# A change to a kernel

A Trainium2 kernel in Tile for eight cores. Each change is traced through the code before it is run; then its result is given, and at the end why.

## The inputs

From the reference program:

~~~python
kernel_name = 'mk_conv_preact_d1_conv_nchw256_r2_33fb9d'
_drawn_inputs = setup_float32
def setup_float32(seed: int=0):
    np.random.seed(seed)
    _w = jnp.asarray
    def _rec_inputs():
        import jax
        import jax.numpy as jnp
        _gk = jax.random.key(0)
        x = -0.0003929 + 0.9999 * jax.random.normal(jax.random.fold_in(_gk, 1), (32, 128, 32, 32), jnp.float32)
        return x
    x = _rec_inputs()
    def _L0_conv_setup():
        import jax, jax.numpy as jnp
        import numpy as np
        KERNEL = 3
        PAD = KERNEL // 2
        def cal_wfft_ortho(weight, n, cout, cin):
            nf = n // 2 + 1
            vfft = jnp.fft.rfft2(weight, s=(n, n), norm='ortho')
            vfft = jnp.transpose(vfft, (2, 3, 0, 1))
            vH = jnp.conj(jnp.swapaxes(vfft, -1, -2))
            wfft = vH @ vfft
            perturb_ratio = 1e-05
            eps = jnp.mean(jnp.diagonal(wfft, axis1=-2, axis2=-1), axis=-1) * perturb_ratio
            m = wfft.shape[-1]
            wfft = wfft + eps[..., None, None] * jnp.eye(m, dtype=wfft.dtype)
            N = vfft.shape[-2]
            I = jnp.eye(N, dtype=wfft.dtype)
            ortho = I - 2.0 * (vfft @ jnp.linalg.solve(wfft, vH))
            ortho = ortho[:, :, :cout, :cin]
            return ortho.reshape(n * nf, cout, cin)
        key = jax.random.key(0)
        k1, k2, k3 = jax.random.split(key, 3)
        B, C, H = (32, 128, 32)
        x = jax.random.normal(k1, (B, C, H, H), dtype=jnp.float32)
        weight = jax.random.normal(k2, (C, C - 1, KERNEL, KERNEL), dtype=jnp.float32) * 0.05
        bias = jax.random.normal(k3, (C,), dtype=jnp.float32) * 0.01
        return {'x': x, 'weight': weight, 'bias': bias}
    _L0_conv_all = _L0_conv_setup()
    _L0_conv_in = {k: v for k, v in _L0_conv_all.items() if k in ('weight', 'bias')}
    del _L0_conv_all
    return {'x': x, 'L0_conv_weight': _L0_conv_in['weight'], 'L0_conv_bias': _L0_conv_in['bias']}
def setup_float32(seed=0):
    import zlib
    import numpy as np
    out = dict(_drawn_inputs(seed))
    spreads = {}
    factors = {}
    for name, (base, spread) in spreads.items():
        noise = np.random.default_rng([zlib.crc32(name.encode()), seed]).standard_normal(out[name].shape)
        drawn = base * np.exp(spread * noise) if base else spread * noise
        out[name] = jnp.asarray(drawn.astype(out[name].dtype))
    for name, factor in factors.items():
        out[name] = (out[name] * factor).astype(out[name].dtype)
    return out
def setup_inputs():
    return {k: jnp.asarray(v).astype(jnp.bfloat16) for k, v in setup_float32(0).items()}
~~~

## The kernel

This version passes the check below.

~~~python
import contextlib
import numpy as np
import ml_dtypes
import concourse.bass as bass
from concourse import mybir
from concourse.libnrt import (
    PhysicalAddress,
    get_dma_mask_from_physical,
    logical_to_physical_core_id,
)
from concourse.kernels.custom_comms.mesh import (
    tile_mesh_alltoall_device,
    tile_mesh_einops_device,
)
F32 = mybir.dt.float32
BF = mybir.dt.bfloat16
OP = mybir.AluOpType
ACT = mybir.ActivationFunctionType
AX = mybir.AxisListType
NF = 34
NS = 19
G = 4
NL = NS * G
GROUPS = [list(range(8))]
SCHED = {mybir.EngineType.PE, mybir.EngineType.Activation, mybir.EngineType.DVE}
def input_shard_spec():
    return {"x": (("core_a", "core_b", "hbm"), None, None, None)}
def _freqs():
    fr = []
    for kw in range(18):
        for kh in range(18 if kw in (0, 17) else NF):
            fr.append((kh, kw))
    return fr
def _tables():
    fr = _freqs()
    n = len(fr)
    e = np.arange(8 * NL)
    kh = np.array([fr[i % n][0] for i in e], np.float64)
    kw = np.array([fr[i % n][1] for i in e], np.float64)
    wt = np.where(np.isin(kh, (0, 17)) & np.isin(kw, (0, 17)), 1.0, 2.0)
    wt = np.where(e < n, wt, 0.0)
    h, w = np.meshgrid(np.arange(32) - 15.5, np.arange(32) - 15.5, indexing="ij")
    h, w = h.ravel(), w.ravel()
    ph = 2 * np.pi * (kh[:, None] * h + kw[:, None] * w) / NF
    fwd = np.stack([np.cos(ph), -np.sin(ph)], 1)
    fwd = fwd.reshape(8, NL, 2, 8, 128).transpose(4, 3, 0, 2, 1)
    order = [list(range(128 * q, min(128 * q + 128, 8 * NL))) for q in range(5)]
    inv = np.zeros((128, 2, 5, 512))
    for q, rows in enumerate(order):
        for c, fn in enumerate((np.sin, np.cos)):
            inv[: len(rows), c, q] = (fn(ph) * (2.0 * wt / (NF * NF))[:, None])[rows, 0:512]
    disp = [(0, 0)] + [(a, b) for a in range(-2, 3) for b in range(-2, 3) if a > 0 or (a == 0 and b > 0)]
    epsa = np.zeros((13, 5, 128))
    for i, (a, b) in enumerate(disp):
        e = np.cos(2 * np.pi * ((kh * a + kw * b) % NF) / NF) * (2 if i else 1)
        for q, rows in enumerate(order):
            epsa[i, q, : len(rows)] = e[rows]
    lane = np.zeros((8, 58, 128))
    epst = np.zeros((8, 13, 128))
    for r in range(8):
        for g in range(G):
            for s in range(32):
                f = r * NL + g * NS + (s if s < NS else 0)
                for i, (a, b) in enumerate(disp):
                    p = 2 * np.pi * ((kh[f] * a + kw[f] * b) % NF) / NF
                    lane[r, i, 32 * g + s] = np.cos(p)
                    epst[r, i, 32 * g + s] = np.cos(p) * (2 if i else 1)
                    if i:
                        lane[r, 12 + i, 32 * g + s] = np.cos(p)
                        lane[r, 32 + i, 32 * g + s] = -np.sin(p)
                        lane[r, 44 + i, 32 * g + s] = np.sin(p)
    bf = ml_dtypes.bfloat16
    return (
        np.ascontiguousarray(fwd).astype(bf),
        np.ascontiguousarray(inv).astype(bf),
        lane.astype(np.float32),
        epst.astype(np.float32),
        epsa.astype(np.float32),
        disp,
    )
def kernel(tc, ins, outs):
    nc = tc.nc
    x, wgt, bias, out = ins["x"], ins["L0_conv_weight"], ins["L0_conv_bias"], outs[0]
    bf = ml_dtypes.bfloat16
    fwd_np, inv_np, lane_np, eps_np, epsa_np, disp = _tables()
    epsa_d = nc.inline_tensor(epsa_np, name="t_epsa")
    fwd_d = nc.inline_tensor(fwd_np, name="t_fwd")
    inv_d = nc.inline_tensor(inv_np, name="t_inv")
    lane_d = nc.inline_tensor(lane_np, name="t_lane")
    eps_d = nc.inline_tensor(eps_np, name="t_eps")
    id_f_d = nc.inline_tensor(np.eye(128, dtype=np.float32), name="t_idf")
    nid_d = nc.inline_tensor(-np.eye(128, dtype=np.float32), name="t_nid")
    id_b_d = nc.inline_tensor(np.eye(128).astype(bf), name="t_idb")
    grp_np = (np.arange(128)[:, None] // 4 == np.arange(128)[None, :] // 4).astype(np.float32) / 4
    grp_d = nc.inline_tensor(grp_np, name="t_grp")
    J = np.zeros((32, 32))
    J[:16, 16:] = -np.eye(16)
    J[16:, :16] = np.eye(16)
    JT = np.kron(np.eye(4), J.T).astype(np.float32)
    jt_d = nc.inline_tensor(JT, name="t_jt")
    eye16 = np.concatenate([np.eye(16), np.zeros((16, 16))], 0)
    eye_np = np.ascontiguousarray(np.broadcast_to(np.tile(eye16, (4, 1))[:, None, :], (128, NS, 16))).astype(bf)
    eye_d = nc.inline_tensor(eye_np, name="t_eye")
    c_dram = nc.dram_tensor("c_scr", [128, 25, 128], F32)
    g_dram = nc.dram_tensor("g_scr", [8, 16, 2, G, NS, 32], BF)
    u_dram = nc.dram_tensor("u_scr", [128, 4096], BF)
    pid = nc.sync.partition_id()
    off = {}
    cur = 0
    def lay(name, size):
        nonlocal cur
        off[name] = cur
        cur += (size + 31) // 32 * 32
    lay("Y0", NL * 112 * 4)
    lay("YS0", NL * 32 * 4)
    lay("YS1", NL * 32 * 4)
    lay("YSb0", NL * 32 * 2)
    lay("YSb1", NL * 32 * 2)
    lay("Z0", NL * 128 * 2)
    lay("MTbd", NS * 128 * 4)
    lay("AM", G * NS * 16 * 4)
    lay("MTb", NS * 128 * 2)
    lay("Mtmp", 48 * 32 * 4)
    lay("Gk", 8 * NS * 32 * 2)
    lay("C", 16 * 112 * 4)
    lay("W", 2 * 16 * 32 * 4)
    lay("T0", 2 * 15 * 16 * 4)
    lay("T1", 2 * 15 * 16 * 4)
    lay("T2", 2 * 15 * 16 * 4 + 256)
    lay("Tt", NS * 160 * 2)
    lay("small", 640)
    lay("X", 60544)
    X = off["X"]
    with (
        tc.sbuf_pool(name="cst", bufs=1) as cst,
        tc.sbuf_pool(name="big", bufs=1) as pool,
        tc.psum_pool(name="pcr", bufs=3) as pcr,
        tc.psum_pool(name="pss", bufs=1) as pss,
        tc.psum_pool(name="pbg", bufs=2) as pbg,
    ):
        idb = cst.tile([128, 128], BF, name="idb")
        jt = cst.tile([128, 128], F32, name="jt")
        lane = cst.tile([58, 128], F32, name="lane")
        epst = cst.tile([13, 128], F32, name="epst")
        eps_f = cst.tile([128, 5], F32, name="eps_f")
        eye = cst.tile([128, NS, 16], BF, name="eye")
        def t(name, shape, dt, o):
            return pool.tile(shape, dt, name=name, tag="%s_%d" % (name, o), offset=o)
        def pc(shape, dt=F32, name="pc"):
            return pcr.tile(shape, dt, name=name, tag="pc")
        def pb(shape, dt=F32, name="pb"):
            return pbg.tile(shape, dt, name=name, tag="pb")
        wn = t("wn", [128, 127, 9], BF, off["Y0"])
        nc.sync.dma_start(out=wn[:], in_=wgt[:, :, :, :].rearrange("i j a b -> i j (a b)"))
        nc.scalar.dma_start(out=idb[:], in_=id_b_d[:, :])
        nid = cst.tile([128, 128], F32, name="nid")
        nc.scalar.dma_start(out=nid[:], in_=nid_d[:, :])
        nc.sync.dma_start(out=lane[:], in_=lane_d[bass.ds(pid, 1), :, :].rearrange("o d l -> (o d) l"))
        nc.sync.dma_start(out=epst[:], in_=eps_d[bass.ds(pid, 1), :, :].rearrange("o d l -> (o d) l"))
        nc.scalar.dma_start(out=jt[:], in_=jt_d[:, :])
        wT = t("wT", [127, 9, 128], BF, off["Y0"] + 2304)
        for a in range(0, 9, 3):
            ps = pb([127, 3, 128], BF, name="pw")
            for j in range(3):
                nc.tensor.transpose(ps[:, j, :], wn[:, :, a + j], idb[:])
            (nc.scalar.copy if a == 3 else nc.vector.tensor_copy)(wT[:, a : a + 3, :], ps[:])
        SK = t("SK", [128, 25, 128], F32, off["Y0"] + 8192)
        dtmp = t("dtmp", [128, 13, 128], F32, off["Y0"] + 8192 + 12800)
        dg = cst.tile([128, 13], F32, name="dg")
        ones = cst.tile([128, 1], F32, name="ones")
        nc.gpsimd.memset(ones[:], -1e-5 / 127.0)
        taps = [(a, b) for a in range(3) for b in range(3)]
        disp = disp + [(-a, -b) for a, b in disp[1:]]
        for lo, hi in ((0, 8), (8, 13), (13, 21), (21, 25)):
            ps = pb([128, 8, 128], name="pk")
            m = hi - lo
            for n_, d in enumerate(disp[lo:hi]):
                pr = [
                    (taps.index(p), taps.index(q))
                    for p in taps
                    for q in taps
                    if (p[0] - q[0], p[1] - q[1]) == d
                ]
                for j, (p, q) in enumerate(pr):
                    nc.tensor.matmul(
                        ps[:, n_, :], lhsT=wT[:, p, :], rhs=wT[:, q, :], start=j == 0, stop=j == len(pr) - 1
                    )
            nc.scalar.copy(SK[:, lo:hi, :], ps[:, :m, :])
            if lo < 13:
                nc.vector.tensor_mul(dtmp[:, lo:hi], SK[:, lo:hi, :], nid[:].unsqueeze(1).to_broadcast([128, m, 128]))
                nc.vector.reduce_sum(dg[:, lo:hi], dtmp[:, lo:hi], axis=AX.X)
        trc = pc([13, 1])
        nc.tensor.matmul(trc[:], lhsT=dg[:], rhs=ones[:], start=True, stop=True)
        trs = cst.tile([13, 1], F32, name="trs")
        nc.vector.tensor_copy(trs[:], trc[:])
        epr = pc([1, 128])
        nc.tensor.matmul(epr[:], lhsT=trs[:], rhs=epst[:], start=True, stop=True)
        erow = cst.tile([1, 128], F32, name="erow")
        nc.vector.tensor_copy(erow[:], epr[:])
        nc.scalar.dma_start(out=lane[25:26, :], in_=erow[:])
        epsa = t("epsa", [13, 640], F32, off["T0"])
        nc.sync.dma_start(out=epsa[:], in_=epsa_d[:, :, :].rearrange("i q p -> i (q p)"))
        epp = pc([128, 5])
        for i in range(5):
            nc.tensor.matmul(epp[:, i : i + 1], lhsT=epsa[:, 128 * i : 128 * i + 128], rhs=trs[:], start=True, stop=True)
        nc.vector.tensor_copy(eps_f[:], epp[:])
        nidb = cst.tile([128, 128], BF, name="nidb")
        nc.gpsimd.tensor_copy(nidb[:], nid[:])
        hidb = cst.tile([128, 128], BF, name="hidb")
        nc.gpsimd.tensor_scalar_mul(hidb[:], nid[:], -0.5)
        jtb = cst.tile([128, 128], BF, name="jtb")
        nc.gpsimd.tensor_copy(jtb[:], jt[:])
        side = []
        def acopy(out, in_):
            side.append(nc.scalar.copy(out, in_))
            return side[-1]
        def aneg(out, in_):
            side.append(nc.scalar.mul(out, in_, -1.0))
            return side[-1]
        at_off = {
            0: X,
            1: X + 16512,
            2: X + 30976,
            3: X + 43392,
            4: X,
            5: X + 8320,
            6: off["C"] + 2048,
            7: X + 14592,
        }
        At, As, Ct = {}, {}, {}
        def load_C(k):
            Jk = 128 - 16 * k
            Ct[k] = C = t("C%d" % k, [58, 16, Jk], F32, off["YS0"] if k == 0 else off["C"] + (4096 if k == 5 else 0))
            i = slice(16 * k, 16 * k + 16)
            nc.scalar.dma_start(out=C[25:26], in_=id_f_d[i, 16 * k :].rearrange("(o i) j -> o i j", o=1))
            src = c_dram[i, :, 16 * k :]
            nc.sync.dma_start(out=C[0:25], in_=src.rearrange("i d j -> d i j"))
            nc.sync.dma_start(out=C[32:57], in_=src.rearrange("i d j -> d i j"))
            As[k] = t("At%d" % k, [128, Jk + 1, 32], F32, at_off[k])
            At[k] = As[k][:, 0:Jk, :]
        def gen_A(k):
            C, Jk = Ct[k], 128 - 16 * k
            for j0 in range(0, Jk, 32):
                jn = min(32, Jk - j0)
                ps = pb([128, 2, 16, 32], name="psa")
                for v, r in ((0, slice(0, 26)), (1, slice(32, 57))):
                    mm = nc.tensor.matmul(
                        ps[:, v, :, 0:jn],
                        lhsT=lane[r],
                        rhs=C[r, :, j0 : j0 + jn],
                        start=True,
                        stop=True,
                        tile_position=(32 * v, 0),
                    )
                acopy(
                    As[k][:, j0 + 1 : j0 + 1 + jn, :].rearrange("p j (c i) -> p c i j", c=2),
                    ps[:, :, :, 0:jn],
                )
            return mm
        def flip_A(k, b):
            if b < 8 - k:
                nc.vector.transpose(As[k][:, 16 * b : 16 * b + 16, :], As[k][:, 16 * b + 1 : 16 * b + 17, :])
        def leaf_w():
            W = t("W", [128, 2, 16, 32], F32, off["W"])
            nc.gpsimd.memset(W[:, :, :, 16:32], 0.0)
            nc.gpsimd.memset(W[:, 0, :, :].rearrange("p i j -> p (i j)")[:, 16:512:33], 1.0)
            return W
        def bc(v, n, w):
            return v.to_broadcast([128, 2, n, w])
        fin_ = {}
        def newton(e, W, lo, hi, k):
            dv, r, rr, tt = (fin_[n] for n in ("dv", "r", "rr", "tt"))
            wd = W[:, 0].rearrange("p i j -> p (i j)")[:, 33 * lo : 33 * (hi - 1) + 1 : 33]
            i = slice(lo, hi)
            if e is nc.gpsimd:
                e.tensor_mul(rr[:, i], r[:, i], wd)
                e.tensor_mul(rr[:, i], rr[:, i], r[:, i])
                e.tensor_scalar(rr[:, i], rr[:, i], 0.5, 1.5, op0=OP.mult, op1=OP.add)
                e.tensor_mul(tt[:, i], rr[:, i], r[:, i])
                return
            e.tensor_mul(rr[:, i], r[:, i], wd)
            yield
            e.scalar_tensor_tensor(out=rr[:, i], in0=rr[:, i], scalar=0.5, in1=r[:, i], op0=OP.mult, op1=OP.mult)
            yield
            e.scalar_tensor_tensor(out=tt[:, i], in0=rr[:, i], scalar=1.5, in1=r[:, i], op0=OP.add, op1=OP.mult)
            yield
        R1 = 10
        def planes(e, W, lo, hi):
            MP, tt = fin_["MP"], fin_["tt"]
            tb = tt[:, lo:hi].unsqueeze(2).to_broadcast([128, hi - lo, 16])
            for pl in (0, 1):
                e.tensor_mul(MP[:, lo:hi, pl, :], tb, W[:, 1 - pl, lo:hi, 16:32])
        def leaf(k, W):
            dt = F32 if k < 7 else BF
            fin_["dv"] = dv = t("dv", [128, 16], F32, off["small"])
            fin_["r"] = t("r", [128, 16], F32, off["small"] + 64)
            fin_["tt"] = t("tt", [128, 16], F32, off["small"] + 128)
            fin_["rr"] = t("rr", [128, 16], F32, off["small"] + 192)
            for p in range(16):
                n = 15 - p
                if p == R1:
                    fin_["MP"] = MP = t("MP", [128, 16, 4, 16], dt, off["T0"])
                    nc.scalar.activation(fin_["r"][:, 0:R1], dv[:, 0:R1], ACT.Sqrt, scale=-1.0)
                    list(newton(nc.gpsimd, W, 0, R1, k))
                    planes(nc.gpsimd, W, 0, R1)
                    nc.scalar.mul(MP[:, 0:R1, 2:4, :], MP[:, 0:R1, 0:2, :], -1.0)
                if n == 0:
                    fin_["end"] = nc.vector.reciprocal(dv[:, p : p + 1], W[:, 0, p, p : p + 1])
                    break
                w = 16
                T0 = t("T0", [128, 2, n, w], F32, off["T0"] if p < R1 else off["T0"] + 4096 + 0)
                T1 = t("T1", [128, 2, n, w], F32, off["T1"] if p < R1 else off["T0"] + 4096 + 640)
                T2 = t("T2", [128, 2, n, w], F32, off["T2"] if p < R1 else off["T0"] + 4096 + 1280)
                row = W[:, :, p, p + 1 : p + 1 + w].unsqueeze(2)
                cr = W[:, 0, p + 1 : 16, p].unsqueeze(2).to_broadcast([128, n, w])
                ci = bc(W[:, 1, p + 1 : 16, p].unsqueeze(1).unsqueeze(3), n, w)
                nc.vector.tensor_mul(T0[:, 0], row[:, 0].to_broadcast([128, n, w]), cr)
                nc.vector.reciprocal(dv[:, p : p + 1], W[:, 0, p, p : p + 1])
                nc.vector.tensor_mul(T1[:], bc(row, n, w), ci)
                nc.vector.tensor_mul(T0[:, 1], row[:, 1].to_broadcast([128, n, w]), cr)
                nc.vector.tensor_sub(T2[:, 0], T1[:, 1], T0[:, 0])
                nc.vector.scalar_tensor_tensor(out=T2[:, 1], in0=T0[:, 1], scalar=-1.0, in1=T1[:, 0], op0=OP.mult, op1=OP.subtract)
                for c in (0, 1):
                    sub = W[:, c, p + 1 : 16, p + 1 : p + 1 + w]
                    nc.vector.scalar_tensor_tensor(out=sub, in0=T2[:, c], scalar=dv[:, p : p + 1], in1=sub, op0=OP.mult, op1=OP.add)
            return dv
        def tr_M(Mtmp, blk, st, lo, hi):
            return nc.vector.transpose(
                Mtmp[:, 16 * blk + lo : 16 * blk + hi, :],
                fin_["MP"][:, lo:hi, st : st + 2, :].rearrange("p i c j -> p i (c j)"),
            )
        def finish(k, W, dv):
            MP = fin_["MP"]
            Mtmp = t("Mtmp", [128, 48, 32], F32 if k < 7 else BF, off["Mtmp"])
            nc.scalar.activation(fin_["r"][:, R1:], dv[:, R1:], ACT.Sqrt, scale=-1.0)
            st = newton(nc.vector, W, R1, 16, k)
            with tc.issue_after(fin_["end"].ins):
                tr_M(Mtmp, 2, 0, 0, R1)
            next(st)
            tr_M(Mtmp, 1, 1, 0, R1)
            next(st)
            next(st)
            planes(nc.vector, W, R1, 16)
            nc.vector.tensor_scalar_mul(MP[:, R1:, 2:4, :], MP[:, R1:, 0:2, :], -1.0)
            tr_M(Mtmp, 2, 0, R1, 16)
            return Mtmp, tr_M(Mtmp, 1, 1, R1, 16)
        MTbd = t("MTbd", [128, NS, G, 32], F32, off["MTbd"])
        MTb = t("MTb", [128, NS, G, 32], BF, off["MTb"])
        nc.gpsimd.memset(MTbd[:], 0.0)
        nc.gpsimd.memset(MTb[:].rearrange("p s q c -> p (s q c)").bitcast(F32), 0.0)
        AM = t("AM", [128, G, NS, 16], F32, off["AM"])
        nc.gpsimd.memset(AM[:], 0.0)
        def spread_M(Mtmp, dst, e):
            for g in range(G):
                src = Mtmp[32 * g : 32 * g + 32, 16:48, 0:NS].rearrange("p c s -> p s c")
                (nc.gpsimd.tensor_copy if g == 3 else e)(dst[32 * g : 32 * g + 32, :, g, :], src)
        Y, YS, YSb, Z = {}, {}, {}, {}
        psS = pss.tile([128, 16, 32], F32, name="psS", tag="psS")
        def chunks(k):
            return [c for c in range(2) if k > 4 * c]
        def alloc_chunk(c):
            if c == 0:
                Y[0] = t("Y0", [128, G, NS, 112], F32, off["Y0"])
            else:
                Y[1] = t("Y1", [128, G, NS, 48], F32, X + 16768)
            for g in range(G):
                nc.gpsimd.memset(Y[c][:, g], 0.0)
        def ycols(c, k, k1=8):
            b = 16 + 64 * c
            return slice(16 * k - b, 16 * k1 - b)
        def rounds(N):
            nb, s0, res = 512 // N, 0, []
            while s0 < NS:
                m = min(2 * nb, NS - s0)
                h = (m + 1) // 2
                res.append((s0, h, m - h))
                s0 += m
            return res
        def views(ps, s0, h, h2, N):
            if h == h2:
                return [(ps[:, 0:2, 0 : h * N].rearrange("p b (s j) -> p b s j", j=N), s0, s0 + 2 * h)]
            res = [(ps[:, 0:1, 0 : h * N].rearrange("p b (s j) -> p b s j", j=N), s0, s0 + h)]
            if h2:
                res.append((ps[:, 1:2, 0 : h2 * N].rearrange("p b (s j) -> p b s j", j=N), s0 + h, s0 + h + h2))
            return res
        def bank(ps, s0, h, h2, N):
            for b, lo, m in ((0, s0, h), (1, s0 + h, h2)):
                if m:
                    yield lo, lo + m, ps[:, b, 0 : m * N].rearrange("p (s j) -> p s j", j=N)
        thirds = [(0, 8), (8, 16), (16, 19)]
        def turn(c, ps, s0, s1, e):
            nc.tensor.matmul(ps[:], lhsT=jt[:], rhs=YS[c][:, :, s0:s1, 0, :], start=True, stop=True)
            return e(YS[c][:, :, s0:s1, 1, :], ps[:])
        def prep_YS(k):
            for c in chunks(k):
                YS[c] = t("YS%d" % c, [128, G, NS, 2, 16], F32, off["YS%d" % c])
                if k == 4 * c + 1:
                    nc.gpsimd.memset(YS[c][:], 0.0)
                    continue
                nc.gpsimd.tensor_copy(YS[c][:, :, :, 0, :], Y[c][:, :, :, ycols(c, k, k + 1)])
                for s0, s1 in thirds:
                    turn(c, pc([128, G, s1 - s0, 16]), s0, s1, acopy)
        def crit(k, Mtmp):
            c = k // 4
            P = slice(32 * (k % 4), 32 * (k % 4) + 32)
            last = {}
            quarters = [list(range(q, NS, 4)) for q in range(G)]
            def factor_mm(ps, cols):
                for tq in range(5):
                    for q in range(G):
                        s = 4 * tq + q
                        if s < NS:
                            nc.tensor.matmul(
                                ps[q // 2][32 * q : 32 * q + 32, tq],
                                lhsT=Mtmp[:, cols, s],
                                rhs=AM[:, :, s, :],
                                start=True,
                                stop=True,
                                tile_position=(0, 32 * q),
                            )
            def evac(v, q, ps):
                m = len(quarters[q])
                return (nc.scalar.copy if q >= 2 else nc.vector.tensor_copy)(
                    YS[c][P, :, q::4, v, :], ps[q // 2][32 * q : 32 * q + 32, 0:m].rearrange("p t g j -> p g t j")
                )
            psM = [pc([128, 5, G, 16], name="psm") for _ in range(2)]
            factor_mm(psM, slice(16, 48))
            tr_M(Mtmp, 0, 2, 0, 16)
            flips = ([(k + 1, b) for b in range(7 - k)] if k < 4 else []) + ([(k + 2, b) for b in range(6 - k)] if 3 <= k < 6 else [])
            flips = flips[::-1]
            def flip(n):
                for _ in range(min(n, len(flips))):
                    flip_A(*flips.pop())
            flip(1)
            psJ = pb([128, 2, 512], name="psj")
            psJ = [psJ[:, h, 0 : 5 * G * 16].rearrange("p (t g j) -> p t g j", t=5, g=G) for h in range(2)]
            factor_mm(psJ, slice(0, 32))
            for q in (0, 2, 1, 3):
                evac(0, q, psM)
            ns = NS if k else 32
            nc.tensor.matmul(psS[:, :, 0:ns], lhsT=nid[:], rhs=At[k + 1][:, 0:16, 0:ns], start=True, stop=False)
            for q in (0, 2, 1, 3):
                i = evac(1, q, psJ)
            last["act"] = i
            flip(3)
            for q in (0, 2, 1, 3):
                for s in quarters[q]:
                    for g in range(G):
                        last["pe"] = nc.tensor.matmul(
                            psS[32 * g : 32 * g + 32, :, s],
                            lhsT=YS[c][:, g, s],
                            rhs=YS[c][:, g, s, 0, :],
                            start=False,
                            stop=s == 15,
                            tile_position=(0, 32 * g),
                        )
            flip(9)
            W = leaf_w()
            nc.vector.transpose(W[:, :, :, 0:16].rearrange("p c i j -> p j (c i)"), psS[:])
            return W, last
        def cast_YS(k):
            for cc in chunks(k):
                YSb[cc] = t("YSb%d" % cc, [128, G, NS, 32], BF, off["YSb%d" % cc])
                nc.gpsimd.tensor_copy(YSb[cc][:], YS[cc][:].rearrange("p g s c i -> p g s (c i)"))
        def seed_T(k):
            if k % 4:
                c = k // 4
                P = slice(32 * (k % 4), 32 * (k % 4) + 32)
                nc.gpsimd.tensor_copy(
                    YSb[c][P].rearrange("p g s i -> p (g s) i"),
                    nidb[P, P].unsqueeze(1).to_broadcast([32, NL, 32]),
                )
                for g in range(G):
                    nc.gpsimd.tensor_copy(Z[c][P, g, :, 32:64], Gk[32 * g : 32 * g + 32, k])
        def rest_Y(k, Mtmp):
            Jr = 128 - 16 * (k + 2)
            c = k // 4
            P = slice(32 * (k % 4), 32 * (k % 4) + 32)
            for s0, h, h2 in rounds(Jr):
                ps = pb([128, 2, 512], name="psy")
                for lo, hi, v in bank(ps, s0, h, h2, Jr):
                    for s in range(lo, hi):
                        for g in range(G):
                            nc.tensor.matmul(
                                v[32 * g : 32 * g + 32, s - lo, :],
                                lhsT=MTbd[:, s, g, :],
                                rhs=At[k][:, 32:, s],
                                start=True,
                                stop=True,
                                tile_position=(0, 32 * g),
                            )
                for v, lo, hi in views(ps, s0, h, h2, Jr):
                    for g in range(G):
                        nb = v.shape[1]
                        acopy(
                            Y[c][P, g, lo:hi, ycols(c, k + 2)].rearrange("p (b s) j -> p b s j", b=nb),
                            v[32 * g : 32 * g + 32],
                        )
        def rest_S(k):
            schur(k + 1, k // 4, 1)
            for g in range(G):
                Pg = slice(32 * g, 32 * g + 32)
                nc.gpsimd.tensor_copy(AM[Pg, g], At[k + 1][Pg, 16:32, 0:NS].rearrange("p j s -> p s j"))
        def schur(m, cc, b0):
            N = 128 - 16 * (m + b0)
            j = slice(16 * b0, 128 - 16 * m)
            for s0, h, h2 in rounds(N):
                ps = pb([128, 2, 512], name="pss")
                for lo, hi, v in bank(ps, s0, h, h2, N):
                    nc.tensor.matmul(v, lhsT=nid[:], rhs=At[m][:, j, lo:hi].rearrange("p j s -> p s j"), start=True, stop=False)
                    for s in range(lo, hi):
                        for g in range(G):
                            nc.tensor.matmul(
                                v[32 * g : 32 * g + 32, s - lo, :],
                                lhsT=YS[cc][:, g, s],
                                rhs=Y[cc][:, g, s, ycols(cc, m + b0)],
                                start=False,
                                stop=s == hi - 1,
                                tile_position=(0, 32 * g),
                            )
                for v, lo, hi in views(ps, s0, h, h2, N):
                    aneg(At[m][:, j, lo:hi].rearrange("p j (b s) -> p b s j", b=v.shape[1]), v)
        Tts = {}
        def aux_T(k):
            N = 32 + 16 * k
            c = k // 4
            if k % 4 == 0:
                wd = 128 if c == 0 else 192
                Z[c] = t("Z%d" % c, [128, G, NS, wd], BF, off["Z0"] if c == 0 else X + 31360)
                for g in range(G):
                    for s0, s1 in ((0, 10), (10, NS)):
                        nc.gpsimd.memset(Z[c][:, g, s0:s1].rearrange("p s j -> p (s j)").bitcast(F32), 0.0)
            Tts[k] = Tt = t("Tt", [128, NS, N + 16], BF, off["Tt"])
            nc.gpsimd.tensor_copy(Tt[:, :, N : N + 16], eye[:])
            if k == 0:
                nc.gpsimd.tensor_copy(Tt[:, :, 0:32], Gk[:, 0])
            else:
                ch = chunks(k)[::-1]
                for s0, h, h2 in rounds(N):
                    ps = pb([128, 2, 512], name="pst")
                    for lo, hi, v in bank(ps, s0, h, h2, N):
                        for s in range(lo, hi):
                            for ci, cc in enumerate(ch):
                                n = min(N, 96) if cc == 0 else N
                                for g in range(G):
                                    nc.tensor.matmul(
                                        v[32 * g : 32 * g + 32, s - lo, 0:n],
                                        lhsT=YSb[cc][:, g, s, :],
                                        rhs=Z[cc][:, g, s, 32 : 32 + n],
                                        start=ci == 0,
                                        stop=ci == len(ch) - 1 and k != 4,
                                        tile_position=(0, 32 * g),
                                    )
                            if k == 4:
                                nc.tensor.matmul(v[:, s - lo, 0:32], lhsT=nidb[:], rhs=Gk[:, k, s], start=False, stop=True)
                    for v, lo, hi in views(ps, s0, h, h2, N):
                        aneg(Tt[:, lo:hi, 0:N].rearrange("p (b s) j -> p b s j", b=v.shape[1]), v)
        def aux_Z(k, Mtmp):
            Tt = Tts[k]
            c = k // 4
            P = slice(32 * (k % 4), 32 * (k % 4) + 32)
            N2 = 48 + 16 * k
            for s0, h, h2 in rounds(N2):
                ps = pb([128, 2, 512], name="psz")
                for lo, hi, v in bank(ps, s0, h, h2, N2):
                    for s in range(lo, hi):
                        nc.tensor.matmul(v[:, s - lo, :], lhsT=MTb[:, s].rearrange("p q c -> p (q c)"), rhs=Tt[:, s, :], start=True, stop=True)
                for v, lo, hi in views(ps, s0, h, h2, N2):
                    for g in range(G):
                        acopy(
                            Z[c][P, g, lo:hi, 32 : 32 + N2].rearrange("p (b s) j -> p b s j", b=v.shape[1]),
                            v[32 * g : 32 * g + 32],
                        )
            if k in (3, 6):
                K = 128 if k == 3 else 96
                for s0 in range(0, NS, 4):
                    s1 = min(NS, s0 + 4)
                    ps = pc([128, G, s1 - s0, 32])
                    nc.tensor.matmul(ps[0:K], lhsT=jtb[0:K, 0:K], rhs=Z[c][0:K, :, s0:s1, 32:64], start=True, stop=True)
                    acopy(Z[c][0:K, :, s0:s1, 0:32], ps[0:K])
        nc.sync.dma_start(out=c_dram[0:16, :, :], in_=SK[0:16])
        load_C(0)
        nc.scalar.dma_start(out=c_dram[16:128, :, :], in_=SK[16:128])
        W = leaf_w()
        mmA = gen_A(0)
        nc.vector.tensor_scalar_mul(W[:, :, :, 0:16].rearrange("p c i j -> p j c i"), As[0][:, 1:17, :].rearrange("p j (c i) -> p j c i", c=2), -1.0)
        for b in range(8):
            flip_A(0, b)
        for g in range(G):
            Pg = slice(32 * g, 32 * g + 32)
            nc.scalar.copy(AM[Pg, g], At[0][Pg, 16:32, 0:NS].rearrange("p j s -> p s j"))
        alloc_chunk(0)
        M = {0: finish(0, W, leaf(0, W))[0]}
        fin = None
        xb = t("xb", [128, 4, 1024], BF, X + 30976)
        nc.scalar.dma_start(out=xb[:], in_=x[:, :, :, :].rearrange("b c h w -> c b (h w)"))
        grp = t("grp", [128, 128], F32, off["Tt"])
        nc.scalar.dma_start(out=grp[:], in_=grp_d[:, :])
        nc.scalar.dma_start(out=eye[:], in_=eye_d[:, :, :])
        bsb = cst.tile([128, 1], BF, name="bsb")
        nc.scalar.dma_start(out=bsb[:], in_=bias[:].rearrange("(c o) -> c o", o=1))
        Ef = t("Ef", [128, 8, 8, 2, NL], BF, off["Z0"])
        nc.scalar.dma_start(out=Ef[:], in_=fwd_d[:, :, :, :, :])
        st = cst.tile([128, 4, 2], F32, name="st")
        bst = cst.tile([128, 2, nc.vector.BN_STATS_DIM], F32, name="bst")
        mv = cst.tile([128, 4, 2], F32, name="mv")
        m2 = cst.tile([128, 4], F32, name="m2")
        for b in range(4):
            for h in range(2):
                nc.vector.bn_stats(bst[:, h, :], xb[:, b, 512 * h : 512 * h + 512])
            nc.vector.bn_aggr(mv[:, b, :], bst[:])
        nc.vector.tensor_mul(m2[:], mv[:, :, 0], mv[:, :, 0])
        nc.vector.tensor_copy(st[:, :, 0], mv[:, :, 0])
        nc.vector.tensor_add(st[:, :, 1], mv[:, :, 1], m2[:])
        gps = pc([128, 4, 2])
        nc.tensor.matmul(gps[:], lhsT=grp[:], rhs=st[:], start=True, stop=True)
        gm = cst.tile([128, 4], F32, name="gm")
        gv = cst.tile([128, 4], F32, name="gv")
        rs = cst.tile([128, 4], F32, name="rs")
        gb_ = cst.tile([128, 4], F32, name="gb_")
        s1 = cst.tile([128, 4], F32, name="s1")
        b1 = cst.tile([128, 4], F32, name="b1")
        nc.vector.tensor_copy(gm[:], gps[:, :, 0])
        nc.vector.tensor_mul(m2[:], gm[:], gm[:])
        nc.vector.tensor_sub(gv[:], gps[:, :, 1], m2[:])
        nc.vector.tensor_scalar(gv[:], gv[:], 0.0, 1e-5, op0=OP.max, op1=OP.add)
        nc.scalar.activation(gv[:], gv[:], ACT.Sqrt)
        nc.vector.reciprocal(rs[:], gv[:])
        nc.vector.scalar_tensor_tensor(out=gb_[:], in0=gm[:], scalar=-1.0, in1=rs[:], op0=OP.mult, op1=OP.mult)
        nc.vector.tensor_scalar(s1[:], rs[:], -1.0, 1.0, op0=OP.mult, op1=OP.add)
        nc.vector.scalar_tensor_tensor(out=b1[:], in0=gb_[:], scalar=-1.0, in1=bsb[:].to_broadcast([128, 4]), op0=OP.mult, op1=OP.add)
        gbf = t("gbf", [128, 4, 1024], BF, off["Gk"])
        for b in range(4):
            nc.gpsimd.tensor_scalar(gbf[:, b, :], xb[:, b, :], rs[:, b : b + 1], gb_[:, b : b + 1], op0=OP.mult, op1=OP.add)
        u0 = t("u0", [128, 4, 1024], BF, off["YS1"])
        for b in range(4):
            nc.gpsimd.tensor_scalar(u0[:, b, :], xb[:, b, :], s1[:, b : b + 1], b1[:, b : b + 1], op0=OP.mult, op1=OP.add)
        u1 = t("u1", [128, 4, 2, 512], BF, off["Z0"])
        for b in range(4):
            nc.gpsimd.tensor_add(u1[:, b, 0], u0[:, b, 0:512], u0[:, b, 1023:511:-1])
            nc.gpsimd.tensor_sub(u1[:, b, 1], u0[:, b, 0:512], u0[:, b, 1023:511:-1])
        nc.sync.dma_start(out=u_dram[:, :], in_=u1[:].rearrange("p b c s -> p (b c s)"))
        with tc.issue_after(mmA.ins):
            gT = t("gT", [128, 8, 4, 128], BF, X + 39168)
            for b in range(4):
                for h in range(2):
                    ps = pc([128, 4, 128], BF)
                    for j in range(4):
                        sc = 4 * h + j
                        nc.tensor.transpose(ps[:, j, :], gbf[:, b, 128 * sc : 128 * sc + 128], idb[:])
                    nc.scalar.copy(gT[:, 4 * h : 4 * h + 4, b, :], ps[:])
            Gh = t("Gh", [128, 8, 2 * NL, 4], BF, X + 47360)
            for b in range(4):
                for r0 in range(0, 8, 3):
                    rn = min(3, 8 - r0)
                    ps = pc([128, rn, 2 * NL])
                    for sc in range(8):
                        nc.tensor.matmul(
                            ps[:],
                            lhsT=gT[:, sc, b, :],
                            rhs=Ef[:, sc, r0 : r0 + rn].rearrange("p r c f -> p r (c f)"),
                            start=sc == 0,
                            stop=sc == 7,
                        )
                    nc.scalar.copy(Gh[:, r0 : r0 + rn, :, b], ps[:])
        Gr = t("Gr", [128, 8, 2 * NL * 4], BF, off["Z0"])
        tile_mesh_alltoall_device(
            tc, Gr[:], Gh[:].rearrange("p r f b -> p r (f b)"), replica_groups=GROUPS
        )
        Go = t("Go", [128, 2 * NL, 8, 4], BF, off["YS1"])
        nc.gpsimd.tensor_copy(Go[:], Gr[:].rearrange("p r (f b) -> p f r b", b=4))
        for k in range(8):
            nc.sync.dma_start(
                out=g_dram[k].rearrange("i c g s b -> i (c g s b)"),
                in_=Go[16 * k : 16 * k + 16].rearrange("p f r b -> p (f r b)"),
            )
        Gk = t("Gk", [128, 8, NS, 32], BF, off["Gk"])
        for g in range(G):
            for c in range(2):
                nc.sync.dma_start(
                    out=Gk[32 * g + 16 * c : 32 * g + 16 * c + 16],
                    in_=g_dram[:, :, c, g, :, :].rearrange("k i s b -> i k s b"),
                )
        load_C(1)
        gen_A(1)
        prep_YS(1)
        for k in range(7):
            if k == 4:
                alloc_chunk(1)
            with contextlib.ExitStack() as st_:
                if fin is not None:
                    st_.enter_context(tc.issue_after(fin.ins))
                st_.enter_context(tc.manual_schedule(engines=SCHED))
                W, last = crit(k, M[k])
            dv = leaf(k + 1, W)
            side.clear()
            ms = {0: [2], 1: [3], 2: [4, 5], 3: [6], 4: [7]}.get(k, [])
            with tc.issue_after(last["pe"].ins), tc.issue_after(last["act"].ins):
                for m in ms:
                    load_C(m)
                if k < 6:
                    spread_M(M[k], MTbd, acopy)
                spread_M(M[k], MTb, nc.gpsimd.tensor_copy)
                aux_T(k)
                if k < 6:
                    rest_Y(k, M[k])
                cast_YS(k + 1)
                if k < 6:
                    rest_S(k)
                    prep_YS(k + 2)
                seed_T(k + 1)
                if 3 <= k < 6:
                    schur(k + 2, 0, 0)
                for m in ms:
                    gen_A(m)
            with contextlib.ExitStack() as st_:
                for i in side[-6:]:
                    st_.enter_context(tc.issue_after(i.ins))
                M[k + 1], fin = finish(k + 1, W, dv)
            with tc.issue_after(last["pe"].ins), tc.issue_after(last["act"].ins):
                aux_Z(k, M[k])
        aux_T(7)
        Tt = Tts[7]
        TJ = t("TJ", [128, NS, 64], BF, off["C"])
        nc.gpsimd.tensor_copy(TJ[:, :, 32:64], Tt[:, :, 0:32])
        for s0, s1 in ((0, 10), (10, NS)):
            ps = pc([128, s1 - s0, 32], name="pj")
            nc.tensor.matmul(ps[:], lhsT=jtb[:], rhs=Tt[:, s0:s1, 0:32], start=True, stop=True)
            acopy(TJ[:, s0:s1, 0:32], ps[:])
        Pp = t("Pp", [128, G, NS, 64], BF, off["Y0"] + 10240)
        for g0 in (0, 2):
            for s0, s1 in thirds:
                ps = pb([128, 2, 8, 64], name="psx")
                for s in range(s0, s1):
                    for g in (g0, g0 + 1):
                        lo, hi = ps[0:64, g - g0, s - s0, :], ps[64:128, g - g0, s - s0, :]
                        nc.tensor.matmul(lo, lhsT=Z[1][0:96, g, s, 64:128], rhs=Z[1][0:96, g, s, 0:64], start=True, stop=False, tile_position=(0, 0))
                        nc.tensor.matmul(hi, lhsT=Z[1][0:96, g, s, 128:192], rhs=Z[1][0:96, g, s, 0:64], start=True, stop=True, tile_position=(0, 64))
                        nc.tensor.matmul(lo, lhsT=Z[0][:, g, s, 64:128], rhs=Z[0][:, g, s, 0:64], start=False, stop=True, tile_position=(0, 0))
                acopy(Pp[:, g0 : g0 + 2, s0:s1], ps[:, :, 0 : s1 - s0])
        MH = t("MH", [128, NS, G, 32], BF, off["MTbd"])
        nc.gpsimd.memset(MH[:].rearrange("p s q c -> p (s q c)").bitcast(F32), 0.0)
        for g in range(G):
            src = M[7][32 * g : 32 * g + 32, 16:48, 0:NS].rearrange("p c s -> p s c")
            (nc.scalar.copy, nc.vector.tensor_copy)[g % 2](MTb[32 * g : 32 * g + 32, :, g, :], src)
        MQ = t("MQ", [128, 16, 3, 16], BF, off["AM"])
        Mc = t("Mc", [128, 32, 32], BF, off["MTbd"] + 4864)
        tb = fin_["tt"][:].unsqueeze(1).to_broadcast([128, 16, 16])
        for pl, c, sg in ((2, 1, 1.0), (1, 0, 1.0), (0, 1, -1.0)):
            nc.vector.scalar_tensor_tensor(
                out=MQ[:, :, pl, :], in0=tb, scalar=sg, in1=W[:, c, :, 16:32].rearrange("p i j -> p j i"), op0=OP.mult, op1=OP.mult
            )
        for st_ in (0, 1):
            nc.vector.transpose(
                Mc[:, 16 - 16 * st_ : 32 - 16 * st_, :], MQ[:, :, st_ : st_ + 2, :].rearrange("p j c i -> p j (c i)")
            )
        for g in range(G):
            src = Mc[32 * g : 32 * g + 32, :, 0:NS].rearrange("p c s -> p s c")
            (nc.gpsimd.tensor_copy if g == 3 else nc.vector.tensor_copy)(MH[32 * g : 32 * g + 32, :, g, :], src)
        def lanes_mm(name, L, R, o):
            D = t(name, [128, NS, 64], BF, o)
            for ti, (s0, s1) in enumerate(thirds):
                ps = pc([128, s1 - s0, 64], name="psq")
                for s in range(s0, s1):
                    nc.tensor.matmul(ps[:, s - s0], lhsT=L[:, s].rearrange("p q c -> p (q c)"), rhs=R[:, s], start=True, stop=True)
                (nc.vector.tensor_copy if ti == 1 else nc.scalar.copy)(D[:, s0:s1], ps[:])
            return D
        Zp = lanes_mm("Zp", MTb, TJ, off["C"] + 2432)
        Q = lanes_mm("Q", MH, Zp, off["T0"] + 2048)
        Einv = t("Einv", [128, 2, 5, 512], BF, off["Y0"])
        nc.sync.dma_start(out=Einv[:], in_=inv_d[:, :, :, :])
        u1 = t("u1", [128, 4, 2, 512], BF, X + 19456)
        nc.sync.dma_start(out=u1[:].rearrange("p b c s -> p (b c s)"), in_=u_dram[:, :])
        Xs = t("Xs", [128, 32, 2 * NL], BF, X)
        for g0 in (0, 2):
            for s0, s1 in thirds:
                n = s1 - s0
                ps = pb([128, 2, 8, 64], name="psx")
                for g in (g0, g0 + 1):
                    nc.tensor.matmul(ps[:, g - g0, 0:n], lhsT=idb[:], rhs=Pp[:, g, s0:s1], start=True, stop=False)
                for s in range(s0, s1):
                    for g in (g0, g0 + 1):
                        P = slice(32 * g, 32 * g + 32)
                        for h in (0, 64):
                            nc.tensor.matmul(
                                ps[h : h + 64, g - g0, s - s0, :],
                                lhsT=Tt[P, s, 32 + h : 96 + h],
                                rhs=Q[P, s, :],
                                start=False,
                                stop=s == s1 - 1,
                                tile_position=(32 * g, h),
                            )
                for g in (g0, g0 + 1):
                    f0 = g * NS + s0
                    (nc.vector.tensor_copy if g % 2 else nc.scalar.copy)(
                        Xs[:, :, 2 * f0 : 2 * (f0 + n)].rearrange("p b (f c) -> p f c b", c=2),
                        ps[:, g - g0, 0:n, :].rearrange("p f (c b) -> p f c b", c=2),
                    )
        Xr = t("Xr", [128, 4, 16 * NL], BF, X + 9728)
        tile_mesh_einops_device(
            tc,
            Xr[:].rearrange("p b (r f) -> p b r f", r=8),
            Xs[:].rearrange("p (r b) f -> p r b f", r=8),
            rearrange="R p S b f -> S p b R f",
            replica_groups=GROUPS,
        )
        Xt = t("Xt", [128, 4, 2, 5, 128], BF, off["Y0"] + 20480)
        ob = t("ob", [128, 4, 1024], BF, X + 27648)
        def turn_X(b):
            for c in range(2):
                for q0, q1 in ((0, 4), (4, 5)):
                    kn = 128 if q0 == 0 else 96
                    ps = pc([128, 4, 128], BF, name="pst")
                    for q in range(q0, q1):
                        src = Xr[:, b, c + 256 * q : 256 * q + 2 * kn : 2]
                        nc.tensor.transpose(ps[0:kn, q - q0, :], src, idb[:])
                    o, i = Xt[0:kn, b, c, q0:q1], ps[0:kn, 0 : q1 - q0, :]
                    e = eps_f[0:kn, q0:q1].unsqueeze(2).to_broadcast([kn, q1 - q0, 128])
                    if q0:
                        nc.scalar.activation(o, i, ACT.Copy, scale=eps_f[0:kn, 4:5])
                    else:
                        nc.vector.tensor_mul(o, i, e)
        turn_X(0)
        for b in range(4):
            ps = pb([128, 2, 512], name="pso")
            for c in (0, 1):
                for q in range(5):
                    kn = 128 if q < 4 else 96
                    nc.tensor.matmul(ps[:, c, :], lhsT=Xt[0:kn, b, c, q, :], rhs=Einv[0:kn, c, q, :], start=q == 0, stop=False)
                nc.tensor.matmul(ps[:, c, :], lhsT=hidb[:], rhs=u1[:, b, 1 - c, :], start=False, stop=True)
                if c == 0:
                    od = t("od", [128, 512], F32, X + 35840 + 2048 * (b % 2))
                    nc.scalar.copy(od[:], ps[:, 0, :])
            nc.vector.tensor_add(ob[:, b, 0:512], ps[:, 1, :], od[:])
            nc.vector.tensor_sub(ob[:, b, 1023:511:-1], ps[:, 1, :], od[:])
            if b < 3:
                turn_X(b + 1)
        ev = t("ev", [128, 8, 4, 1024], BF, off["YS0"])
        ov = out[:, :, :, :].rearrange("(r b) c h w -> b c r (h w)", b=4)
        with tc.collective(replica_groups=GROUPS, shared_outs=[ev[:]], sems=4) as cc:
            for arm in tc.SwitchCoreId([mybir.EngineType.Pool, mybir.EngineType.SP], n=256):
                rank = arm.logical % 8
                root = arm.logical - rank
                phys = [logical_to_physical_core_id(root + r, arm.node_id_4, trn_type="TRN2") for r in range(8)]
                masks = [get_dma_mask_from_physical(p, phys[0]) for p in phys]
                if rank:
                    to = PhysicalAddress.from_phys(phys[0], node_id=arm.node_id_4)
                    for b in range(4):
                        cc.remote_dma(
                            ev[:, rank, b],
                            ob[:, b],
                            remote_sem=cc.sems[b],
                            pid=to.pnc,
                            routing_id=to.rid,
                            dma_engine_mask=masks[rank],
                        )
                else:
                    cc.wait_entry_barrier(synchronizes=[ev[:]])
                    arrivals = sum(bin(m).count("1") for m in masks[1:])
                    for b in range(4):
                        nc.sync.dma_start(out=ov[b, :, 0], in_=ob[:, b])
                        cc.wait_inc(cc.sems[b], arrivals, acquire=[ev[:, 1:8, b]])
                        nc.sync.dma_start(out=ov[b, :, 1:8], in_=ev[:, 1:8, b])
~~~

## The check

Each version is built for the chip and then run in the instruction-level simulator with its race detector on. The run must end, and the outputs must be finite and agree with the reference within bounds. A version can fail by a data race, a semaphore race, a deadlock, NaN or inf, wrong values, a read of memory that it has not written, or a refusal by the build. The simulator fills memory that was never written with NaN and refuses most reads of bytes that still belong to an earlier tile. Tile gives a tile its slot at its first write; tiles of one tag take their slots in the order in which the code first writes them, while other ready work may be reordered; a deadlock over slots is found when the kernel is built.

## Change 1, to the kernel above

~~~diff
--- before.py
+++ after.py
@@ -235,9 +235,10 @@
             nc.scalar.dma_start(out=C[25:26], in_=id_f_d[i, 16 * k :].rearrange("(o i) j -> o i j", o=1))
             src = c_dram[i, :, 16 * k :]
             nc.sync.dma_start(out=C[0:25], in_=src.rearrange("i d j -> d i j"))
-            nc.sync.dma_start(out=C[32:57], in_=src.rearrange("i d j -> d i j"))
+            return_ = nc.sync.dma_start(out=C[32:57], in_=src.rearrange("i d j -> d i j"))
             As[k] = t("At%d" % k, [128, Jk + 1, 32], F32, at_off[k])
             At[k] = As[k][:, 0:Jk, :]
+            return return_
         def gen_A(k):
             C, Jk = Ct[k], 128 - 16 * k
             for j0 in range(0, Jk, 32):
@@ -388,8 +389,8 @@
                 if m:
                     yield lo, lo + m, ps[:, b, 0 : m * N].rearrange("p (s j) -> p s j", j=N)
         thirds = [(0, 8), (8, 16), (16, 19)]
-        def turn(c, ps, s0, s1, e):
-            nc.tensor.matmul(ps[:], lhsT=jt[:], rhs=YS[c][:, :, s0:s1, 0, :], start=True, stop=True)
+        def turn(c, k, ps, s0, s1, e):
+            nc.tensor.matmul(ps[:], lhsT=jt[:], rhs=Y[c][:, :, s0:s1, ycols(c, k, k + 1)], start=True, stop=True)
             return e(YS[c][:, :, s0:s1, 1, :], ps[:])
         def prep_YS(k):
             for c in chunks(k):
@@ -397,9 +398,9 @@
                 if k == 4 * c + 1:
                     nc.gpsimd.memset(YS[c][:], 0.0)
                     continue
-                nc.gpsimd.tensor_copy(YS[c][:, :, :, 0, :], Y[c][:, :, :, ycols(c, k, k + 1)])
+                fin_["prep"] = nc.gpsimd.tensor_copy(YS[c][:, :, :, 0, :], Y[c][:, :, :, ycols(c, k, k + 1)])
                 for s0, s1 in thirds:
-                    turn(c, pc([128, G, s1 - s0, 16]), s0, s1, acopy)
+                    turn(c, k, pc([128, G, s1 - s0, 16]), s0, s1, acopy)
         def crit(k, Mtmp):
             c = k // 4
             P = slice(32 * (k % 4), 32 * (k % 4) + 32)
@@ -579,12 +580,16 @@
                     nc.tensor.matmul(ps[0:K], lhsT=jtb[0:K, 0:K], rhs=Z[c][0:K, :, s0:s1, 32:64], start=True, stop=True)
                     acopy(Z[c][0:K, :, s0:s1, 0:32], ps[0:K])
         nc.sync.dma_start(out=c_dram[0:16, :, :], in_=SK[0:16])
-        load_C(0)
-        nc.scalar.dma_start(out=c_dram[16:128, :, :], in_=SK[16:128])
+        ld = load_C(0)
+        with tc.issue_after(ld.ins):
+            bulk = nc.sync.dma_start(out=c_dram[16:128, :, :], in_=SK[16:128])
         W = leaf_w()
+        ps = pc([128, 2, 16, 16], name="psw")
+        for v, r in ((0, slice(0, 26)), (1, slice(32, 57))):
+            nc.tensor.matmul(ps[:, v], lhsT=lane[r], rhs=Ct[0][r, :, 0:16], start=v == 0, stop=v == 1, tile_position=(32 * v, 0))
+        nc.vector.tensor_scalar_mul(W[:, :, :, 0:16], ps[:], -1.0)
         mmA = gen_A(0)
-        nc.vector.tensor_scalar_mul(W[:, :, :, 0:16].rearrange("p c i j -> p j c i"), As[0][:, 1:17, :].rearrange("p j (c i) -> p j c i", c=2), -1.0)
-        for b in range(8):
+        for b in range(1, 8):
             flip_A(0, b)
         for g in range(G):
             Pg = slice(32 * g, 32 * g + 32)
@@ -600,7 +605,8 @@
         bsb = cst.tile([128, 1], BF, name="bsb")
         nc.scalar.dma_start(out=bsb[:], in_=bias[:].rearrange("(c o) -> c o", o=1))
         Ef = t("Ef", [128, 8, 8, 2, NL], BF, off["Z0"])
-        nc.scalar.dma_start(out=Ef[:], in_=fwd_d[:, :, :, :, :])
+        with tc.issue_after(bulk.ins):
+            nc.sync.dma_start(out=Ef[:], in_=fwd_d[:, :, :, :, :])
         st = cst.tile([128, 4, 2], F32, name="st")
         bst = cst.tile([128, 2, nc.vector.BN_STATS_DIM], F32, name="bst")
         mv = cst.tile([128, 4, 2], F32, name="mv")
@@ -635,7 +641,7 @@
         u0 = t("u0", [128, 4, 1024], BF, off["YS1"])
         for b in range(4):
             nc.gpsimd.tensor_scalar(u0[:, b, :], xb[:, b, :], s1[:, b : b + 1], b1[:, b : b + 1], op0=OP.mult, op1=OP.add)
-        u1 = t("u1", [128, 4, 2, 512], BF, off["Z0"])
+        u1 = t("u1", [128, 4, 2, 512], BF, X + 30976)
         for b in range(4):
             nc.gpsimd.tensor_add(u1[:, b, 0], u0[:, b, 0:512], u0[:, b, 1023:511:-1])
             nc.gpsimd.tensor_sub(u1[:, b, 1], u0[:, b, 0:512], u0[:, b, 1023:511:-1])
@@ -708,7 +714,8 @@
                 if k < 6:
                     rest_S(k)
                     prep_YS(k + 2)
-                seed_T(k + 1)
+                with tc.issue_after(fin_["prep"].ins) if k < 6 else contextlib.nullcontext():
+                    seed_T(k + 1)
                 if 3 <= k < 6:
                     schur(k + 2, 0, 0)
                 for m in ms:
~~~

### Trace

1. The hunks, in order.
   - `load_C` returns its second `c_dram` load on the sync queue.
   - `turn` takes `k`, and its `rhs` becomes `Y[c][:, :, s0:s1, ycols(c, k, k + 1)]` instead of the copy in `YS[c]`.
   - `prep_YS` stores its gpsimd copy in `fin_["prep"]`.
   - The bulk `c_dram[16:128]` store moves to the sync queue, behind `ld`.
   - A new PSUM tile `psw` `[128, 2, 16, 16]` in tag "pc" takes two matmuls. W comes from it instead of `As[0]`, and `flip_A(0, 0)` is dropped.
   - The `Ef` load moves to the sync queue, behind `bulk`.
   - The first `u1` moves from `off["Z0"]` to `X + 30976`.
   - `seed_T(k + 1)` is queued behind `fin_["prep"]` for k < 6.

2. `load_C` and the bulk store. `ld` is a sync DMA that reads `c_dram[0:16]`; `bulk` writes rows 16 to 127, which are disjoint. Both `c_dram` writes read SK, already written by the four `SK[:, lo:hi, :]` copies. The later `load_C(1)` reads rows 16:32, a DRAM dependency on `bulk` that Tile tracks whichever queue issued it. The edge runs from an earlier instruction to a later one, so no cycle arises.

3. `turn`. Does the moved read find bytes that were written? `alloc_chunk` zeroes all of `Y[c]`, and `rest_Y(k)` fills its P rows from column block k+2.
   - For k = 0, `prep_YS(2)` reads columns 16 to 31 of `Y[0]`: block 2 on rows 0:32, zeros elsewhere.
   - For k = 3, `prep_YS(5)` takes c = 0 through the copy, while c = 1 meets `k == 4 * c + 1` and is only memset.
   - For k = 5, `prep_YS(7)` reads columns 32:48 of `Y[0]` and of `Y[1]`, where 7·16−64−16 = 32, inside 48 wide.

   The copied plane holds the same float32 values, so the product is unchanged. The largest output is 4·8·16 = 512 float32, one bank. PE reading Y in SBUF is legal.

4. `fin_["prep"]`. `prep_YS(k + 2)` sets it in every trip with k < 6, because chunk 0 with k+2 from 2 to 7 never takes the `continue`. The edge to `seed_T` joins two gpsimd instructions in code order. At k = 3, `seed_T(4)` does nothing. At k = 6 the null context is used. This place closes.

5. `u1` at `X + 30976`. It is 4·2·512·2 = 8192 bytes, ending at X+39168, exactly where `gT` begins. `xb` occupies the same 8192 bytes. Its readers are `bn_stats`, the `gbf` scalars and the `u0` scalars, all traced before `u1`, and none needs `u1`. `u1` therefore gets the bytes after `xb` is released. `At1` ends at X+16512+113·128 = X+30976, so it does not reach in; `At2` comes later, after the store to `u_dram`. The `Ef` load still has only the `Z0` bytes to wait for, and the queue change adds only an order behind `bulk`.

6. Values of W. `As[0][p, 1+j, (c i)]` held `psa[p, c, i, j]`, and the old line put −As into `W[c, i, j]`. The new line writes −`ps[p, c, i, j]` to the same index. Lanes are unflipped in both, since the old read came before the flips. The first 16 columns of `At[0]` lose their flip. Who reads them? AM takes `16:32` and `rest_Y(0)` takes `32:`; `crit` and `schur` read `At[k + 1]` and up. Flip b = 1 writes 16:32 from 17:33, with no need of b = 0. This place closes.

7. Operands of the new matmuls. `lane[0:26]` has `erow` loaded into row 25, and `Ct[0]` has rows 0:26 and 32:57 loaded by three DMAs before use. For the second matmul, `start=v == 0` gives False. The first one cleared the bits of the whole bank over all four quadrants and set only columns 0 to 255. Columns 256 to 511 are clear, so the second overwrites. The accumulate flags therefore give the right numbers if the two run one after the other.

8. Where do those outputs lie? `psw` is 2·16·16·4 = 2048 bytes per partition, exactly one PSUM bank. `ps[:, 0]` is bytes 0 to 1023 and `ps[:, 1]` bytes 1024 to 2047, on all 128 partitions. The positions are `tile_position=(32 * v, 0)`: row tile 0 with K = 26, then row tile 32 with K = 25. These are two different row tiles writing all four quadrants of a single bank.

9. Does anything hold the second matmul until the first has finished writing? The Trainium skill, in its PSUM page, says different row tiles may not access one bank at the same time, that software must synchronise them, and that a collision was measured at four or more float32 columns per matmul; here each has 256. The TensorE page adds that matmuls in distinct row groups run concurrently, a few nanoseconds apart. Both sit on the PE queue, so Tile gives them queue order only, and no instruction on another engine comes between them that the second depends on. The start/stop chain is a flag, not a wait.

10. Comparison with other row-tiled places. In `gen_A`, `psa` is `[128, 2, 16, 32]`, so v = 0 and v = 1 each own a 2048-byte bank. In the `Xs` loop, `ps[:, g - g0]` is 8·64·4 = 2048 bytes, again one bank per row tile g. Those layouts keep row tiles apart; `psw` halves the inner width to 16 and puts both in one bank.

11. Forecast. Steps 2 to 7 leave no fault in the DMA moves, Y reads, `u1` placement or W values. The finding is step 8: adjacent matmuls of different row tiles, unordered beyond queue order, write one PSUM bank. It occurs at the very start of the factorisation, on every core, before any later access could go wrong. A bank conflict reported as a data race is expected first; the remaining doubt is whether the check models concurrency between row tiles.

Verdict before the run: it fails with a data race (chance of passing: 10 in 100).

### Result

The version failed with a data race.

~~~text
concourse.bass_interp.WorkerRaceCondition: Worker process crashed during simulation: 1 (exit code 1), 2 (exit code 1), 3 (exit code 1), 4 (exit code 1), 5 (exit code 1), 6 (exit code 1), 7 (exit code 1), 8 (exit code 1)
Worker 1 raised bass_rust.PsumBankConflict: PSUM bank conflict (core 0): PE WRITE(psw_280) and the earlier PE WRITE(psw_280) both use PSUM bank 0, partitions 0-31, and nothing orders them: the earlier instruction is PE instruction #188 and engine PE is only synchronized with PE instructions through #182. PSUM collision: two Tensor Engine matmuls from different row tiles (stationary operands at SBUF partitions 0 and 32, tiling mode 32x128) write the same PSUM bank quadrant (partitions 0-127 and 0-127) without ordering. The PE array runs different row tiles of one tiling mode concurrently; on tr [cut]
Prior Instruction I-281 :  PE Matmult wait:S[DMAHW4_88]>=16 out=[dt.float32@psw_280_set:[[512, 128], [1, 256]]] in=[dt.float32@C0_271_set:[[2048, 26], [128, 16], [1, 16]], dt.float32@lane_113_set:[[128, 26], [1, 128]]] start_tensor_calc=True stop_tensor_calc=False tile_size=(32, 128) tile_position=(0, 0)  update:S[PE_88]++1 layer=timed_kernel
Current Instruction I-282 :  PE Matmult wait:S[DMAHW0_88]>=48 out=[dt.float32@psw_280_set+256:[[512, 128], [1, 256]]] in=[dt.float32@C0_271_set+65536:[[2048, 25], [128, 16], [1, 16]], dt.float32@lane_113_set+4096:[[128, 25], [1, 128]]] start_tensor_calc=False stop_tensor_calc=True tile_size=(32, 128) tile_position=(32, 0)  update:S[PE_88]++1 layer=timed_kernel
Prior Instruction Traceback:
File "kernel.py", line 589, in kernel
nc.tensor.matmul(ps[:, v], lhsT=lane[r], rhs=Ct[0][r, :, 0:16], start=v == 0, stop=v == 1, tile_position=(32 * v, 0))
~~~

## Trying a fix

Steps 8 and 9 found this: matmuls I-281 and I-282 are the two `psw` writes, row tiles 0 and 32, in bank 0. I-282's offset of 256 float32 stays inside that 512-float32 bank. Each row tile needs its own bank, which a two-bank "pb" tile gives.

~~~diff
--- before.py
+++ after.py
@@ -585,8 +585,8 @@
             bulk = nc.sync.dma_start(out=c_dram[16:128, :, :], in_=SK[16:128])
         W = leaf_w()
-        ps = pc([128, 2, 16, 16], name="psw")
+        ps = pb([128, 2, 16, 32], name="psw")
         for v, r in ((0, slice(0, 26)), (1, slice(32, 57))):
-            nc.tensor.matmul(ps[:, v], lhsT=lane[r], rhs=Ct[0][r, :, 0:16], start=v == 0, stop=v == 1, tile_position=(32 * v, 0))
-        nc.vector.tensor_scalar_mul(W[:, :, :, 0:16], ps[:], -1.0)
+            nc.tensor.matmul(ps[:, v, :, 0:16], lhsT=lane[r], rhs=Ct[0][r, :, 0:16], start=True, stop=True, tile_position=(32 * v, 0))
+        nc.vector.tensor_scalar_mul(W[:, :, :, 0:16], ps[:, :, :, 0:16], -1.0)
         mmA = gen_A(0)
         for b in range(1, 8):
~~~

Each plane of `psw` now fills 16·32·4 = 2048 bytes, so v = 0 and v = 1 write separate banks, each starting its own group, as in `gen_A`. Tag "pb" already holds two slots of 4096 bytes, so PSUM stays at eight banks. VectorE reads only the written columns and then frees the slot, so no slot deadlock is in sight. What remains is a fault in the moved DMAs, `u1` or `turn` that the first one hid. Chance of passing: 88 in 100.

The patched version passed the check.

The run confirms that one bank per row tile removes the conflict, and that nothing the first fault hid fails this check; the patched version was not run on a chip. It cures the fault and adds no wait between the two matmuls. `psw` now takes one of the two "pb" slots that `gen_A(0)` also uses, and leaves half of each bank unused. The changes to the queues, `u1` and `turn` passed only together, so none is proven alone.

## Why change 1 failed

The deciding rule is in the Trainium skill's PSUM page: different row tiles may not access one bank at the same time, and software must order them. Before the change W came from `As[0]`, and the `psa` tiles of `gen_A` gave each v its own bank. With separate banks, `start=True` is needed for v = 1 as well, because the first matmul's clear does not reach its bank. A chip would meet this fault too: the same page measured error 1004 at four or more float32 columns per matmul.

The trace in hindsight. The forecast before the first run was right, and steps 8 and 9 decided it. Step 10's contrast holds and is the layout that the patched version takes over. Step 3 is false in "reads columns 32:48 of `Y[0]` and of `Y[1]`": `ycols(0, 7, 8)` is 96:112, inside the 112 columns of `Y[0]`, and only `Y[1]` is read at 32:48; its conclusion stands. The first result settles step 11's doubt, whether the check models row-tile concurrency: it does. The pass of the patched version bears out that the changes closed in steps 2 to 6 do not fail this check.

To carry over. When matmuls of different row tiles write into one PSUM tile, work out in bytes which bank each output falls in: queue order on the Tensor engine, and start/stop flags, do not keep two row tiles of one tiling mode apart in one bank and quadrant.
